# Head-interleaved column order for the q/k projection weights, rotary step and the DRAM staging of turned q/k operands

A Trainium2 kernel in raw Bass, reviewed for correctness before it was run.

## The reference

~~~python
import numpy as np
import jax
import jax.numpy as jnp
def _softmax(x, axis=-1):
    return jax.nn.softmax(x, axis=axis)
def _gelu(x):
    return jax.nn.gelu(x, approximate=True)
def _silu(x):
    return jax.nn.silu(x)
def _sigmoid(x):
    return jax.nn.sigmoid(x)
def _layernorm(x, axis=-1, eps=1e-05):
    m = jnp.mean(x, axis=axis, keepdims=True)
    v = jnp.var(x, axis=axis, keepdims=True)
    return (x - m) / jnp.sqrt(v + eps)
def _scatter_add(tgt, idx, src, axis=0):
    return tgt.at[idx].add(src)
def _segment_sum(src, seg, n):
    return jax.ops.segment_sum(src, seg, n)
kernel_name = 'mk_sandwich_d1_jaxref_r4_190b6e'
def setup_inputs(seed: int=0):
    np.random.seed(seed)
    _w = jnp.asarray
    def _L0_attn_setup():
        import jax, jax.numpy as jnp
        import numpy as np
        H = 16
        def rotate_half(x):
            x1 = x[..., ::2]
            x2 = x[..., 1::2]
            return jnp.concatenate((-x2, x1), axis=-1)
        def rope_cache(n, hd):
            freqs = 10000.0 ** (-jnp.arange(0, hd, 2, dtype=jnp.float32) / hd)
            angles = jnp.arange(n, dtype=jnp.float32)[:, None] * freqs
            sin = jnp.sin(angles)
            cos = jnp.cos(angles)
            sin = jnp.stack([sin, sin], axis=-1).reshape(n, hd)
            cos = jnp.stack([cos, cos], axis=-1).reshape(n, hd)
            return (sin, cos)
        key = jax.random.key(seed)
        k1, k2, k3 = jax.random.split(key, 3)
        dim, inner = (256, 256)
        x = jax.random.normal(k1, (2, 512, dim), dtype=jnp.float32)
        w_qkv = jax.random.normal(k2, (dim, 3 * inner), dtype=jnp.float32) * dim ** (-0.5)
        w_out = jax.random.normal(k3, (inner, dim), dtype=jnp.float32) * inner ** (-0.5)
        b_out = jnp.zeros((dim,), dtype=jnp.float32)
        return {'x': x, 'w_qkv': w_qkv, 'w_out': w_out, 'b_out': b_out}
    _L0_attn_in = _L0_attn_setup()
    def _L0_ffn_setup():
        import jax, jax.numpy as jnp
        import numpy as np
        TOP_K = 2
        key = jax.random.key(seed)
        ks = jax.random.split(key, 7)
        B, L, D, H, E, S = (2, 512, 256, 128, 16, 512)
        s = lambda fan_in: (1.0 / np.sqrt(fan_in)).astype(np.float32)
        return {'x': jax.random.normal(ks[0], (B, L, D), jnp.float32), 'gate_w': jax.random.normal(ks[1], (E, D), jnp.float32) * s(D), 'w1': jax.random.normal(ks[2], (E, H, D), jnp.float32) * s(D), 'w2': jax.random.normal(ks[3], (E, D, H), jnp.float32) * s(H), 'sfc1': jax.random.normal(ks[4], (S, D), jnp.float32) * s(D), 'sfc2': jax.random.normal(ks[5], (S, D), jnp.float32) * s(D), 'sfc3': jax.random.normal(ks[6], (D, S), jnp.float32) * s(S)}
    _L0_ffn_in = _L0_ffn_setup()
    _d = {'L0_attn_x': _L0_attn_in['x'], 'L0_attn_w_qkv': _L0_attn_in['w_qkv'], 'L0_attn_w_out': _L0_attn_in['w_out'], 'L0_attn_b_out': _L0_attn_in['b_out'], 'L0_ffn_gate_w': _L0_ffn_in['gate_w'], 'L0_ffn_w1': _L0_ffn_in['w1'], 'L0_ffn_w2': _L0_ffn_in['w2'], 'L0_ffn_sfc1': _L0_ffn_in['sfc1'], 'L0_ffn_sfc2': _L0_ffn_in['sfc2'], 'L0_ffn_sfc3': _L0_ffn_in['sfc3']}
    _x0 = _d['L0_attn_x']
    _d['L0_attn_x'] = jax.random.normal(jax.random.fold_in(jax.random.key(seed), 1), (8, 512, 256), dtype=_x0.dtype)
    del _x0
    return _d
def reference(L0_attn_x, L0_attn_w_qkv, L0_attn_w_out, L0_attn_b_out, L0_ffn_gate_w, L0_ffn_w1, L0_ffn_w2, L0_ffn_sfc1, L0_ffn_sfc2, L0_ffn_sfc3):
    def _L0_attn_ref(x, w_qkv, w_out, b_out):
        import jax, jax.numpy as jnp
        import numpy as np
        H = 16
        def rotate_half(x):
            x1 = x[..., ::2]
            x2 = x[..., 1::2]
            return jnp.concatenate((-x2, x1), axis=-1)
        def rope_cache(n, hd):
            freqs = 10000.0 ** (-jnp.arange(0, hd, 2, dtype=jnp.float32) / hd)
            angles = jnp.arange(n, dtype=jnp.float32)[:, None] * freqs
            sin = jnp.sin(angles)
            cos = jnp.cos(angles)
            sin = jnp.stack([sin, sin], axis=-1).reshape(n, hd)
            cos = jnp.stack([cos, cos], axis=-1).reshape(n, hd)
            return (sin, cos)
        b, n, dim = x.shape
        qkv = x @ w_qkv
        q, k, v = jnp.split(qkv, 3, axis=-1)
        heads = lambda t: t.reshape(b, n, H, -1).transpose(0, 2, 1, 3)
        q, k, v = (heads(q), heads(k), heads(v))
        hd = q.shape[-1]
        sin, cos = rope_cache(n, hd)
        q = q * cos + rotate_half(q) * sin
        k = k * cos + rotate_half(k) * sin
        scale = hd ** (-0.5)
        dots = jnp.einsum('bhid,bhjd->bhij', q, k) * scale
        attn = jax.nn.softmax(dots, axis=-1)
        out = jnp.einsum('bhij,bhjd->bhid', attn, v)
        out = out.transpose(0, 2, 1, 3).reshape(b, n, H * hd)
        return out @ w_out + b_out
    def _L0_ffn_ref(x, gate_w, w1, w2, sfc1, sfc2, sfc3):
        import jax, jax.numpy as jnp
        import numpy as np
        TOP_K = 2
        B, L, D = x.shape
        E = gate_w.shape[0]
        shared = jnp.einsum('bls,ds->bld', jax.nn.silu(jnp.einsum('bld,sd->bls', x, sfc1)) * jnp.einsum('bld,sd->bls', x, sfc2), sfc3)
        logits = jnp.einsum('bld,ed->ble', x, gate_w)
        top_w, top_idx = jax.lax.top_k(logits, TOP_K)
        top_w = jax.nn.softmax(top_w, axis=-1)
        xf = x.reshape(-1, D)
        T = xf.shape[0]
        idx = top_idx.reshape(T, TOP_K)
        wk = top_w.reshape(T, TOP_K)
        dispatch = jnp.zeros((T, E), xf.dtype).at[jnp.arange(T)[:, None], idx].add(wk)
        h = jax.nn.silu(jnp.einsum('td,ehd->teh', xf, w1))
        moe = jnp.einsum('teh,te,edh->td', h, dispatch, w2)
        return moe.reshape(B, L, D) + shared
    x = L0_attn_x
    x = x + _layernorm(_L0_attn_ref(_layernorm(x, axis=-1), L0_attn_w_qkv, L0_attn_w_out, L0_attn_b_out), axis=-1)
    x = x + _layernorm(_L0_ffn_ref(_layernorm(x, axis=-1), L0_ffn_gate_w, L0_ffn_w1, L0_ffn_w2, L0_ffn_sfc1, L0_ffn_sfc2, L0_ffn_sfc3), axis=-1)
    return x
_drawn_inputs = setup_inputs
def setup_inputs(seed=0):
    import zlib
    import numpy as np
    out = dict(_drawn_inputs(seed))
    spreads = {'L0_attn_b_out': (0.0, 0.1)}
    factors = {}
    for name, (base, spread) in spreads.items():
        noise = np.random.default_rng([zlib.crc32(name.encode()), seed]).standard_normal(out[name].shape)
        drawn = base * np.exp(spread * noise) if base else spread * noise
        out[name] = jnp.asarray(drawn.astype(out[name].dtype))
    for name, factor in factors.items():
        out[name] = (out[name] * factor).astype(out[name].dtype)
    return out
~~~

## The kernel before

This version passed the check below.

Parts that the change does not touch are left out, as marked.

~~~python
import math
import concourse.bass as bass
from concourse import mybir
from contextlib import ExitStack
B, N, D, H, HD = 8, 512, 256, 16, 16
P = 128
QT = N // P
DC = D // P
GH = 4
ROW = D + 2
PADS = 2 * B * N
NT = B * QT
E, HID = 16, 128
S = 512
SC = S // P
TILES = 2 * NT + E
REGION = NT * P + P
RECORDS = E * REGION + E * P
W1, W2 = 0, E * DC * HID
S1 = W2 + E * D
S2, S3 = S1 + DC * S, S1 + 2 * DC * S
ALL = S3 + SC * D
CHUNKS = ALL // N + 2
NG = H // GH
NGT = B * NG
EPS = 1e-5
# ... lines 27 to 30 left out
ALU = mybir.AluOpType
ACT = mybir.ActivationFunctionType
AX = mybir.AxisListType
def attention(nc, ctx, x_in, w_qkv, cos_in, sin_in, ident_in, turns, rows_in, split, later_weights, X, O_rows, ident, pad,
              banks, held_parts, qk, v_first, halves, norm_parts, ahead):
    def sb(name, shape, dt=F32):
        return ctx.enter_context(nc.sbuf_tensor(name, shape, dt))
    def sem(name):
        return ctx.enter_context(nc.semaphore(name))
# ... lines 40 to 47 left out
    O = O_rows[:, :, 0:D]
    qk_raw = [sb(f"qk_raw{i}", [P, 2 * D]) for i in range(2)]
    scratch = sb("scratch", [P, QT * D])
    xn = scratch[:, :].rearrange("p (t d) -> p t d", d=D)
    rope_a, rope_b = scratch[:, 0:2 * D], scratch[:, 2 * D:4 * D]
    v_aug = [v_first, sb("v_aug1", [P, QT, H, 2 * HD])]
    turned_hi = [sb(f"turned_hi{k}", [P, N], F32R) for k in "qk"]
    turned_lo = [sb(f"turned_lo{k}", [P, N], F32R) for k in "qk"]
    q_st = [sb(f"q_st{i}", [P, 4, N], F32R) for i in range(3)]
    k_st = [sb(f"k_st{i}", [P, 4, N], F32R) for i in range(3)]
    probs_all = sb("probs", [P, 4, 2, N])
    probs = [[probs_all[:, 2 * k + p, :, :] for p in range(2)] for k in range(2)]
    w_raw = probs_all[:, 0:2, :, :].rearrange("p a b n -> p (a b n)")[:, 0:DC * 3 * D].rearrange("p (c n) -> p c n", c=DC)
    turned = turns[0:4 * N, :].rearrange("(j k c p a) d -> j k c p (a d)", j=2, k=2, c=2, a=2)
    negmax = [sb(f"negmax{i}", [P, QT, GH]) for i in range(2)]
    parts = sb("parts", [P, GH, 2, QT])
    part_r = sb("part_r", [P, QT, GH], F32R)
    max_rows = sb("max_rows", [GH * 2 * QT, P], F32R)
    turned_av, o_blocks = sb("turned_av", [P, N]), sb("o_blocks", [P, N // 32, 32])
    rden = sb("rden", [P, N // 32])
    score, ring, av, misc = banks[0], banks[1:3], banks[3], banks[4]
    DOUBLE = NGT * 8 - 14
    def score_of(R):
        return ring[0] if R > DOUBLE and R % 2 else score
    held = sem("held")
    filled, x_first, x_second, x_third, x_rest, w_loaded, tables = (
# ... lines 74 to 90 left out
    FIRST_CHUNK = 2
    chunk_at = lambda G: G - FIRST_CHUNK if 0 <= G - FIRST_CHUNK < CHUNKS else None
    LEAD = 14
    ROUNDS = [(G, r) for G in range(-5, NGT) for r in range(8)]
    TAIL = [(NGT, r) for r in range(4)]
# ... lines 96 to 104 left out
    AHEAD_OF_ROUNDS = [
# ... lines 106 to 108 left out
    LAST_AHEAD = (-2, 3)
    FIRST_BY_VECTOR = (1, 2, 3)
    def copied(b, t):
        return b * QT + t + 1 - len(FIRST_BY_VECTOR) * min(b, 1)
    STEADY = {(0, 1): ("v", 4, 0), (0, 5): ("v", 4, 1), (0, 7): ("turn", 4, 0), (1, 1): ("turn", 3, 1), (1, 5): ("xt", 7, 0),
# ... lines 114 to 117 left out
            return ("m", G + 1, 0) if 0 <= G + 1 < NGT else None
        if (G % NG, r) not in STEADY:
            return None
        what, ahead, n = STEADY[G % NG, r]
        b = (G + ahead) // NG
        if not 1 <= b < B or b == 1 and what in ("xt", "qk"):
            return None
        return (what, 2 * b + n // 2, n % 2) if what == "turn" else (what, b, n)
    MISC = [(G, r, misc_at(G, r)) for G, r in ROUNDS if misc_at(G, r)]
    MISC_BEFORE = {now[2]: before[2] for before, now in zip(MISC, MISC[1:])}
    def number(Gn, p, t):
        return Gn * 8 + p * 4 + t
    def rope_products(engine, t, raw, a, b, done):
        heads = lambda x: x.rearrange("p (h d) -> p h d", d=HD)
        src = heads(raw)
        c = cos[:, t, :].unsqueeze(1).broadcast_to([P, 2 * H, HD])
        engine.tensor_tensor(heads(a), src, c, ALU.mult).then_inc(done, 1)
        for half in range(2):
            cols = slice(8 * half, 8 * half + 8)
            engine.tensor_tensor(heads(b)[:, :, cols], src[:, :, 1 - half::2],
                                 sin[:, t, cols].unsqueeze(1).broadcast_to([P, 2 * H, 8]), ALU.mult).then_inc(done, 1)
    def wait_placed(engine, J, kind):
        engine.wait_ge(placed[kind], 16 * 6 * (J + 1))
    def operands(G, p):
        return (st[G // 2 % 3][:, G % 2 * 2 + p, :] for st in (q_st, k_st))
    def norm_at(G):
        b = (G + 8) // NG
        return b if G % NG == 0 and 2 <= b < B else None
    def place(engine, J, kind):
        engine.wait_ge(stored[kind], 32 * (J + 1))
        if J >= 3:
            engine.wait_ge(sc_ps, (J - 3) * 32 + 32)
        st = (q_st, k_st)[kind][J % 3]
        for off, part in ((0, 0), (16, 1 - kind), (32, kind)):
            heads = turned[J % 2, kind, part].rearrange("(h a d) n -> a d h n", a=2, d=HD)
            for a in range(2):
                engine.dma_start(st[64 * a + off:64 * a + off + HD, :, :].bitcast(F32), heads[a]).then_inc(placed[kind], 16)
    def sync_engine(sp):
        sp.dma_start(X[:, 0:QT, :], x_v[:, 0:QT, :]).then_inc(x_first, 16)
        sp.dma_start(w_raw[:, :, :], w_v).then_inc(w_loaded, 16)
        sp.dma_start(ident[:, :], ident_in).then_inc(tables, 16)
        sp.dma_start(cos[:, :, :], cos_in.rearrange("(t p) d -> p t d", p=P)).then_inc(tables, 16)
        sp.dma_start(sin[:, :, :], sin_in.rearrange("(t p) d -> p t d", p=P)).then_inc(tables, 16)
        sp.dma_start(X[:, QT:2 * QT, :], x_v[:, QT:2 * QT, :]).then_inc(x_second, 16)
        experts_t, w_out, gate_t, b_out = later_weights
        split_v = split.rearrange("c p a k r -> c k p a r")
        def load_chunk(c):
            if c > 1:
                sp.wait_ge(chunk_out[c % 2], 32 * (c // 2))
            if c < CHUNKS - 2:
                sp.dma_start(chunk[c % 2], experts_t[:, c * N:(c + 1) * N]).then_inc(chunk_in[c % 2], 16)
            elif c == CHUNKS - 2:
                heads = w_out.rearrange("(a g d) f -> g a d f", a=2, d=HD)
                for g in range(GH):
                    sp.dma_start(chunk[c % 2][32 * g:32 * g + 32, :], heads[g]).then_inc(chunk_in[c % 2], 16)
            else:
                sp.dma_start(chunk[c % 2][:, 0:D], gate_t).then_inc(chunk_in[c % 2], 16)
                sp.dma_start(chunk[c % 2][:, D:2 * D], b_out[None, :].broadcast_to([P, D])).then_inc(chunk_in[c % 2], 16)
        def store_chunk(c):
            sp.wait_ge(chunk_low, c + 1)
            for k, src in enumerate((chunk_hi[c % 2].bitcast(F32), chunk[c % 2])):
                sp.dma_start(split_v[c, k], src.rearrange("p (a r) -> p a r", r=P)).then_inc(chunk_out[c % 2], 16)
        def store(J, kind):
            for part, (src, done) in enumerate(((turned_hi, high_done), (turned_lo, low_done))):
                sp.wait_ge(done, J * 2 + kind + 1)
                sp.dma_start(turned[J % 2, kind, part], src[kind][:, :].bitcast(F32)).then_inc(stored[kind], 16)
        def place_maxima(G):
            sp.wait_ge(mt_done, G + 1)
            for p in range(2):
                for a in range(2):
                    i = 2 * p + a
                    sp.dma_start(q_st[G // 2 % 3][64 * a + 48:64 * a + 50, G % 2 * 2 + p, :].bitcast(F32),
                                 max_rows[2 * QT * i:2 * QT * (i + 1), :].bitcast(F32)).then_inc(max_placed[G % 2], 16)
        sp.wait_ge(consts, 1)
        for i in range(3):
            for st, rows in ((q_st, zero_rows), (k_st, one_rows)):
                for a in range(2):
                    sp.dma_start(st[i][64 * a + 48:64 * a + 64, :, :].bitcast(F32),
                                 rows.unsqueeze(1).broadcast_to([HD, 4, N])).then_inc(rows_set, 16)
        sp.wait_ge(rows_set, 16 * 12)
        for b in range(2, 5):
            sp.dma_start(X[:, b * QT:(b + 1) * QT, :], x_v[:, b * QT:(b + 1) * QT, :]).then_inc(x_third, 16)
        for kind in range(2):
            store(0, kind)
        place(sp, 0, 0)
        for kind in range(2):
            store(1, kind)
        place(sp, 1, 0)
        wait_placed(sp, 0, 1)
        place(sp, 1, 1)
        for G in range(-1, NGT):
            turn, b = G % NG, (G + NG) // NG
            if turn == 1 and 1 <= b < B:
                store(2 * b, 1)
                place(sp, 2 * b, 0)
            if turn == 2 and 1 <= b < B:
                store(2 * b + 1, 0)
            if 0 <= G + 1 < NGT:
                place_maxima(G + 1)
            if G == -1:
                for b in range(5, B):
                    sp.dma_start(X[:, b * QT:(b + 1) * QT, :], x_v[:, b * QT:(b + 1) * QT, :]).then_inc(x_rest, 16)
            if turn == 1 and 1 <= b < B:
                place(sp, 2 * b, 1)
            if chunk_at(G - 1) is not None:
                store_chunk(chunk_at(G - 1))
            if chunk_at(G) is not None:
                load_chunk(chunk_at(G))
            if turn == 2 and 1 <= b < B:
                store(2 * b + 1, 1)
                place(sp, 2 * b + 1, 0)
                place(sp, 2 * b + 1, 1)
            if turn == 0 and 1 <= b < B:
                store(2 * b, 0)
            if G == NGT - 4:
                for i in range(2):
                    sp.wait_ge(chunk_out[i], 32 * (CHUNKS // 2))
                sp.wait_ge(v_ps, 2 * B)
                sp.wait_ge(turn_ps, 4 * B)
                sp.wait_ge(av_ps, (B - 1) * NG * QT)
                ahead["sync"](sp)
            if G == 0:
                sp.dma_start(rows_in[E * REGION:, :].rearrange("(s p) d -> p s d", p=P), pad[:, :].unsqueeze(1).broadcast_to([P, E, ROW])).then_inc(filled, 16)
        sp.wait_ge(filled, 16)
    def gpsimd_engine(pool):
        ahead["constants"]()
        nc.gpsimd.memset(pad[:, 0:D + 1], 0.0)
# ... lines 245 to 270 left out
        def max_split(Gn):
# ... lines 272 to 277 left out
            pool.wait_ge(nm_hi, Gn + 1)
            nc.gpsimd.tensor_copy(part(0), part_r[:, :, :].bitcast(F32)).then_inc(nm_done, 1)
            nc.gpsimd.tensor_tensor(part(1), maxima, part_r[:, :, :].bitcast(F32), ALU.subtract).then_inc(nm_done, 1)
        def chunk_rest(c):
            pool.wait_ge(chunk_high, c + 1)
            nc.gpsimd.tensor_tensor(chunk[c % 2], chunk[c % 2], chunk_hi[c % 2].bitcast(F32), ALU.subtract).then_inc(chunk_low, 1)
        pool.wait_ge(tables, 48)
        row_scale(0)
# ... lines 286 to 314 left out
    def scalar_engine(act):
        def a_job(b, what, n, bank=misc):
            if what == "xt":
                act.wait_ge(xt_ps, b * DC + n + 1)
                if b > 0 and n == 0:
                    act.wait_ge(v_ps, b * 2)
                nc.scalar.copy(xt_hi[:, n, :], bank[:, :]).then_inc(xth_done, 1)
            if what == "qk":
                act.wait_ge(qk_ps, b * QT + n + 1)
                if b * QT + n > 1:
                    act.wait_ge(qk_done, b * QT + n - 1)
                nc.scalar.copy(qk_raw[n % 2][:, :], bank[:, :]).then_inc(qk_out, 1)
            if what == "v":
                act.wait_ge(v_ps, b * 2 + n + 1)
                if b > 1 and n == 0:
                    act.wait_ge(av_ps, (b - 1) * NG * QT)
                nc.scalar.copy(v_aug[b % 2][:, 2 * n:2 * n + 2, :, 0:HD].rearrange("p t h d -> p (t h) d"),
                               bank[:, :].rearrange("p (h d) -> p h d", d=HD)).then_inc(v_done, 1)
        def turned_high(J, kind, bank=misc):
            act.wait_ge(turn_ps, J * 2 + kind + 1)
            if J > 0:
                act.wait_ge(stored[kind], 32 * J)
            nc.scalar.copy(turned_hi[kind][:, :], bank[:, :]).then_inc(high_done, 1)
        def misc_job(what, Gm, p):
            if what == "turn":
                turned_high(Gm, p)
            elif what == "m":
                act.wait_ge(mt_ps, Gm + 1)
                if Gm > 0:
                    act.wait_ge(max_placed[(Gm - 1) % 2], 64 * ((Gm - 1) // 2 + 1))
                nc.scalar.copy(max_rows[:, :], misc[0:GH * 2 * QT, 0:P]).then_inc(mt_done, 1)
            else:
                a_job(Gm, what, p)
        def operand_done():
            act.wait_ge(v_ps, 2 * B)
            act.wait_ge(o_done, 2 * DC)
        act.wait_ge(w_loaded, 16)
        nc.scalar.copy(w_hi[:, :, :], w_raw[:, :, :]).then_inc(w_hi_done, 1)
        act.wait_ge(ones_v, 1)
        for what, b, n, place_of in AHEAD_OF_ROUNDS[:-1]:
            if what == "turn":
                if (b, n) == (1, 0):
                    place(act, 0, 1)
                turned_high(b, n, places[place_of])
            elif what != "qk" or b > 0 or n not in FIRST_BY_VECTOR:
                a_job(b, what, n, places[place_of])
        for G, r in ROUNDS:
            if G >= 0:
                R = G * 8 + r
                before = G * QT + r // 2 - 1
                if before > 0:
                    act.wait_ge(av_ps, before)
                for a in range(2):
                    act.wait_ge(sc_ps, R * 2 + a + 1)
                    nc.scalar.activation(probs[r // 2 % 2][r % 2][:, a, :], score_of(R)[:, a, :], ACT.Exp,
                                         scale=HD ** -0.5).then_inc(exp_done, 1)
            if misc_at(G, r):
                misc_job(*misc_at(G, r))
# ... lines 373 to 375 left out
            if r == 2 and chunk_at(G - 1) is not None:
                c = chunk_at(G - 1)
                act.wait_ge(chunk_in[c % 2], 16 * (c // 2 + 1 + (0, 3, 1)[max(c - CHUNKS + 3, 0)]))
                nc.scalar.copy(chunk_hi[c % 2], chunk[c % 2]).then_inc(chunk_high, 1)
            ahead["scalar"](act, G, r, operand_done)
    def vector_engine(dve):
# ... lines 382 to 391 left out
        def norm_apply(b, t):
# ... lines 393 to 398 left out
            nc.vector.tensor_scalar(xn[:, t, :], X[:, b * QT + t, :], meanvar[:, t, 0:1], rstd[:, t:t + 1],
                                    ALU.subtract, ALU.mult).then_inc(xn_done, 1)
        def xt_low(b, c, bank=misc):
            dve.wait_ge(xth_done, b * DC + c + 1)
            nc.vector.tensor_tensor(xt_lo[:, c, :], bank[:, :], xt_hi[:, c, :].bitcast(F32),
                                    ALU.subtract).then_inc(xtl_done, 1)
        def turned_low(J, kind, bank=misc):
            dve.wait_ge(high_done, J * 2 + kind + 1)
            nc.vector.tensor_tensor(turned_lo[kind][:, :], bank[:, :], turned_hi[kind][:, :].bitcast(F32),
                                    ALU.subtract).then_inc(low_done, 1)
        def row_max(Gn, p, t):
            dve.wait_ge(nat_ps, number(Gn, p, t) + 1)
# ... lines 411 to 414 left out
        def turn_values(Gn):
# ... lines 416 to 419 left out
            dve.wait_ge(av_read, Gn + 1)
            nc.vector.reciprocal(rden[:, :], turned_av[:, HD::2 * HD]).then_inc(rden_done, 1)
        def normalise(Gn):
            half = Gn % 2
# ... lines 424 to 426 left out
            nc.vector.tensor_tensor(
                o_blocks[:, :, half * HD:(half + 1) * HD],
                turned_av[:, :].rearrange("p (q j) -> p q j", j=2 * HD)[:, :, 0:HD],
                rden[:, :].unsqueeze(2).broadcast_to([P, N // 32, HD]), ALU.mult).then_inc(on_done, 1)
        def turn_back(Gn):
            b, c = Gn // NG, Gn % NG // 2
            dve.wait_ge(on_done, Gn + 1)
            if Gn == NGT - NG + 1:
                dve.wait_ge(chunk_out[1], 32 * (CHUNKS // 2))
            nc.vector.transpose(turned_rows(O, b, c), o_blocks[:, :, :].rearrange("p (a q) j -> p a (q j)", a=2)).then_inc(o_done, 1)
        dve.wait_ge(x_first, 16)
        for t in range(QT):
            norm_stats(0, t)
        norm_aggregate(0)
        dve.wait_ge(w_hi_done, 1)
        nc.vector.tensor_tensor(w_lo[:, :, :], w_raw[:, :, :], w_hi[:, :, :].bitcast(F32),
                                ALU.subtract).then_inc(w_split, 1)
        for t in range(QT):
            norm_apply(0, t)
        for c in range(DC):
            xt_low(0, c, places[c])
        dve.wait_ge(x_second, 16)
        for t in range(QT):
            norm_stats(1, t)
        norm_aggregate(1)
        dve.wait_ge(tables, 48)
        for i, t in enumerate(FIRST_BY_VECTOR):
            dve.wait_ge(qk_ps, t + 1)
            if i > 1:
# ... lines 456 to 496 left out
    def tensor_engine(pe):
# ... lines 498 to 565 left out
        def scores(G, p, kt, a):
            R = G * 8 + kt * 2 + p
# ... lines 568 to 583 left out
            if kt == 0:
                pe.wait_ge(v_done, b * 2 + 1)
                if G == 0:
                    pe.wait_ge(qk_out, copied(1, 3))
                if G > 0:
                    pe.wait_ge(av_read, G)
            if kt == QT // 2:
                pe.wait_ge(v_done, b * 2 + 2)
            for i in range(GH):
                last = nc.tensor.matmul(av[32 * i:32 * i + 32, :], v_aug[b % 2][:, kt, g * GH + i, :],
                                        probs[kt % 2][i // 2][:, i % 2, :], start=kt == 0, stop=kt == QT - 1)
            last.then_inc(av_ps, 1)
        pe.wait_ge(w_hi_done, 1)
        pe.wait_ge(tables, 48)
        pe.wait_ge(xn_done, QT)
        def job_ahead(what, b, n, place_of):
            if what == "qk" and b == 0 and n == 0:
                pe.wait_ge(w_split, 1)
            if what == "xt" and b == 1:
                pe.wait_ge(v_done, n + 1)
            if what == "turn":
                turn_job(b, n, places[place_of])
            else:
                a_job(b, what, n, places[place_of])
        for job in AHEAD_OF_ROUNDS[:-1]:
            job_ahead(*job)
        for G, r in ROUNDS:
            if 0 <= G < NGT:
                scores(G, r % 2, r // 2, 0)
            if natural_at(G, r):
# ... lines 614 to 620 left out
            if (G, r) == LAST_AHEAD:
                job_ahead(*AHEAD_OF_ROUNDS[-1])
            ahead["tensor"](pe, G, r, lambda: pe.wait_ge(max_done, NGT * 8))
        attend(NGT - 1, QT - 1)
    return sync_engine, gpsimd_engine, scalar_engine, vector_engine, tensor_engine
# ... lines 626 to 647 left out
def feed_forward(nc, ctx, iota_in, upper_in, split, rows_in, rows_out, out, X, O_rows, ident, pad, before):
    def sb(name, shape, dt=F32):
        return ctx.enter_context(nc.sbuf_tensor(name, shape, dt))
    def sem(name):
        return ctx.enter_context(nc.semaphore(name))
    def live(b):
        return 0 <= b < B
    O = O_rows[:, :, 0:D]
# ... lines 656 to 663 left out
    with ExitStack() as for_attention:
        qk = [for_attention.enter_context(nc.sbuf_tensor(f"qk{i}", [P, QT, 2 * D], F32)) for i in range(2)]
        v_first = for_attention.enter_context(nc.sbuf_tensor("v_aug0", [P, QT, H, 2 * HD], F32))
    shared = sb("shared", [P, (ALL - S1) // P, 2, P], F32R)
    wide_bank = lambda name: ctx.enter_context(nc.psum_tensor(name, [P, 2, N], F32))
    banks = [wide_bank("scores"), wide_bank("ring0"), wide_bank("ring1")]
    banks += [ctx.enter_context(nc.psum_tensor(x, [P, N], F32)) for x in ("av", "misc")]
# ... lines 671 to 676 left out
    split_v = split.rearrange("c p a k r -> p c a k r")
    def part(T, c0, n):
        return [T[:, c0 // P:(c0 + n) // P, k, :].rearrange("p a r -> p (a r)") if n == P else
                T[:, c0 // P:(c0 + n) // P, k, :] for k in range(2)]
# ... lines 681 to 686 left out
    ROWS = [0, 2, 4, 6, 7, 1, 3, 5]
    EARLY = 5
# ... lines 689 to 696 left out
    WO, GW, BIAS = 0, DC * D, DC * D + DC * P
    LAST = B + 1
# ... lines 699 to 703 left out
    RING = {job: n for n, job in enumerate(ring_jobs())}
    RING_AT = ring_jobs()
# ... lines 706 to 711 left out
    def early(m):
        return 0 <= m < EARLY * SC
    def operand_free(engine, b):
        if b == B - 1:
            engine.wait_ge(proj_s, 2 * B)
        else:
            if b > 1:
                engine.wait_ge(gate_s, b - 1)
            if b % 2 == 0 and b > 0:
                engine.wait_ge(g_s, b // 2 * SC)
    def ring_free(pe, job):
        n = RING[job]
# ... lines 724 to 780 left out
    def rows_high(act, b):
        if not live(b):
            return
        if b > 0:
            act.wait_ge(proj_s, 2 * b)
        nc.scalar.copy(projected_rows(0), operand_rows(b)).then_inc(oh_s, 1)
    def rows_low(dve, b):
        if not live(b):
            return
        dve.wait_ge(oh_s, b + 1)
        nc.vector.tensor_tensor(projected_rows(1), operand_rows(b), projected_rows(0).bitcast(F32), ALU.subtract).then_inc(ol_s, 1)
    def high(act, b):
        for c in range(DC):
            act.wait_ge(xt_s, b * DC + c + 1)
            if c == 0:
                operand_free(act, b)
            nc.scalar.copy(operand(b)[0][:, c, :], ring_of(("xt", b, c))[:, :]).then_inc(xh_s, 1)
    def second_norm(act, s):
        act.wait_ge(nmr_s, 2 * s + 2)
# ... lines 800 to 802 left out
    def low(dve, b):
        hi, lo = operand(b)
        for c in range(DC):
            dve.wait_ge(xh_s, b * DC + c + 1)
            nc.vector.tensor_tensor(lo[:, c, :], ring_of(("xt", b, c))[:, :], hi[:, c, :].bitcast(F32), ALU.subtract).then_inc(xl_s, 1)
    def statistics(dve, s, i, source, to):
        n = 2 * s + i
# ... lines 810 to 823 left out
    def residual_rows(dve, s):
        dve.wait_ge(pow_s, s + 1)
        for t in range(QT):
            nc.vector.scalar_tensor_tensor(X[:, s * QT + t, :], bank_y[t // 2][:, t % 2 * D:(t % 2 + 1) * D], rstd[:, t:t + 1],
                                           X[:, s * QT + t, :], ALU.mult, ALU.add).then_inc(z1_s, 1)
        nc.vector.tensor_tensor(shift[:, s * QT:(s + 1) * QT], meanvar[0][:, :, 0], rstd[:, :], ALU.mult).then_inc(nmr_s, 1)
    def second_statistics(dve, s):
        dve.wait_ge(z1_s, (s + 1) * QT)
# ... lines 832 to 834 left out
    def scale_of_mean(dve, s):
# ... lines 836 to 838 left out
        nc.vector.scalar_tensor_tensor(nmr[:, :], meanvar[1][:, :, 0], -1.0, result[:, 0, :],
                                       ALU.mult, ALU.mult).then_inc(nmr_s, 1)
    def ahead_sync(sp):
        sp.dma_start(small.rearrange("p (c a) k r -> p c a k r", a=SC).bitcast(F32), split_v[:, CHUNKS - 2:CHUNKS]).then_inc(small_in, 16)
# ... lines 843 to 854 left out
    def ahead_scalar(act, G, r, operand_done):
        if (G, r) == (NGT - 3, 5):
            operand_done()
            nc.scalar.copy(ident_r[:, :], ident[:, :]).then_inc(masks, 1)
            rows_high(act, 0)
        if (G, r) == (NGT - 1, 1):
# ... lines 861 to 883 left out
    with ExitStack() as sub:
        sbt = lambda name, shape, dt=F32: sub.enter_context(nc.sbuf_tensor("a_" + name, shape, dt))
# ... lines 886 to 967 left out
        def scalar(act):
# ... lines 969 to 973 left out
            def hidden(m):
                act.wait_ge(h_s, m + 1)
                if m > 1:
                    act.wait_ge(y_s, m - 1)
                nc.scalar.copy(h_hi[m % 2][:, :], silu[m % 2][:, :]).then_inc(hh_s, 1)
            def keep(i):
                b = ROWS[i]
                act.wait_ge(y_s, i * SC + SC)
                for h in range(2):
                    act.wait_ge(first_rows[h], 32 * (b + 1))
                    act.wait_ge(copied[h], 32 * (b + 1))
                    at = b * QT + 2 * h
                    nc.scalar.copy(O[:, at:at + 2, :], bank_s[h][:, :].rearrange("p (t d) -> p t d", d=D)).then_inc(kept_s, 1)
            def logits_out(b):
                act.wait_ge(gate_s, b + 1)
                if b > 0:
                    act.wait_ge(lg_s, b)
                nc.scalar.copy(lt[:, :], ring_of(("gate", b, 0))[0:E, :]).then_inc(lt_s, 1)
            second_norm(act, 0)
            act.wait_ge(consts_in, 32)
            nc.scalar.copy(upper_r[:, :], upper[:, :]).then_inc(masks, 1)
            nc.scalar.activation(ones_r[:, :], upper[:, :], ACT.Copy, scale=0.0, bias=1.0).then_inc(masks, 1)
            for s in range(1, LAST + 1):
# ... lines 997 to 1018 left out
        def vector(dve):
            def multiply(m):
                dve.wait_ge(silu_s, m + 1)
                dve.wait_ge(g_s, m + 1)
                nc.vector.tensor_tensor(silu[m % 2][:, :], silu[m % 2][:, :], bank_g[:, :], ALU.mult).then_inc(h_s, 1)
            def hidden_low(m):
                dve.wait_ge(hh_s, m + 1)
                nc.vector.tensor_tensor(h_lo[m % 2][:, :], silu[m % 2][:, :], h_hi[m % 2][:, :].bitcast(F32), ALU.subtract).then_inc(hl_s, 1)
            def best_two(b):
                bank_l = ring_of(("l", b, 0))
# ... lines 1029 to 1034 left out
                dve.wait_ge(ratio_s, b + 1)
                nc.vector.tensor_tensor(power[:, 1, :], top[:, :, 1], top[:, :, 0], ALU.subtract).then_inc(gap_s, 1)
                for t in range(QT):
                    last = nc.vector.max_index(topi[:, t, :], top[:, t, :], bank_l[:, t * E:(t + 1) * E])
# ... lines 1039 to 1059 left out
            def two_weights(b):
# ... lines 1061 to 1065 left out
                dve.wait_ge(inverse_s, b + 1)
                nc.vector.tensor_tensor(second, result[:, 1, :], first, ALU.mult).then_inc(wts_s, 1)
            def slot_rows(b):
                if not live(b):
# ... lines 1070 to 1072 left out
                nc.vector.tensor_tensor(chosen[:, :, :].rearrange("p (t k) e -> p t k e", k=2),
                                        hot[b % 2][:, :, :].rearrange("p (t k) e -> p t k e", k=2),
                                        rank.unsqueeze(2).broadcast_to([P, QT, 2, E]), ALU.mult).then_inc(table_s, 1)
                dve.wait_ge(table_s, 2 * b + 1)
                nc.vector.tensor_reduce(slots[:, :], chosen[:, :, :], AX.X, ALU.add).then_inc(table_s, 1)
                dve.wait_ge(table_s, 2 * b + 2)
                nc.vector.scalar_tensor_tensor(tiles(slots_i, b).rearrange("p t k -> p (t k)"), ids[:, :, :].rearrange("p t k -> p (t k)"), float(REGION),
                                               slots[:, :], ALU.mult, ALU.add).then_inc(slot_s, 1)
            chain = [0]
            def after(instruction):
# ... lines 1083 to 1085 left out
            def counts():
                dve.wait_ge(total_s, 1)
                after(nc.vector.tensor_copy(total[:, :], ring_of(("total", 0, 0))[:, 0:E]))
                nc.vector.scalar_tensor_tensor(counts_i[:, :], iota[0:1, :], float(REGION), total[0:1, :], ALU.mult, ALU.add).then_inc(counts_s, 1)
            def ends():
                after(nc.vector.tensor_tensor(wide[:, :, :], total[:, :].unsqueeze(2).broadcast_to([P, E, NT]),
# ... lines 1092 to 1098 left out
            def owners():
# ... lines 1100 to 1103 left out
                after(nc.vector.tensor_reduce(passed_sum[:, :], passed[:, :, :], AX.X, ALU.add))
                nc.vector.tensor_scalar(owner[:, 0:1], passed_sum[:, 0:1], float(E - 1), float(D // P), ALU.min, ALU.mult).then_inc(table_s, 1)
                nc.vector.scalar_tensor_tensor(owner[:, 1:2], step, float(P), passed_sum[:, 1:2], ALU.mult, ALU.add).then_inc(table_s, 1)
            def tables():
                dve.wait_ge(turned_s, 1)
# ... lines 1109 to 1151 left out
        def tensor(pe):
            def gate(b):
# ... lines 1154 to 1157 left out
                ring_free(pe, ("gate", b, 0))
                products(nc, ring_of(("gate", b, 0))[:, :], [(part(small, GW + c * P, P), (hi[:, c, :], lo[:, c, :])) for c in range(DC)]).then_inc(gate_s, 1)
            def logits(b):
                if not live(b):
# ... lines 1162 to 1181 left out
            def first(m):
# ... lines 1183 to 1188 left out
                if m > 0:
                    pe.wait_ge(silu_s, m)
                products(nc, bank_a[:, :], [(weight(S1 + c * S + n * P, P), turned[c]) for c in range(DC)]).then_inc(a_s, 1)
                if m > 0:
                    pe.wait_ge(h_s, m)
                products(nc, bank_g[:, :], [(weight(S2 + c * S + n * P, P), turned[c]) for c in range(DC)]).then_inc(g_s, 1)
            def second(m):
                if not early(m):
# ... lines 1197 to 1234 left out
    with ExitStack() as sub:
        sbt = lambda name, shape, dt=F32: sub.enter_context(nc.sbuf_tensor("m_" + name, shape, dt))
        msem = lambda name: sub.enter_context(nc.semaphore("m_" + name))
        PAIRS = TILES // 2
        LOADS, HELD = 9, 4
# ... lines 1240 to 1264 left out
        X_AHEAD, SILU_LAG, TURN_LAG, OUT_LAG = 1, 1, 2, 3
        STEPS = range(-X_AHEAD, PAIRS + OUT_LAG + 1)
        M0, M1 = EARLY * SC, B * SC
        NORM_AT = {M0 + q: j for j, q in enumerate((3, 4, 5, 6, 7, 8, 9))}
        ADDED, PLAIN, AHEAD = B - 2, 2, 6
# ... lines 1270 to 1272 left out
        def sends(i):
            return 32 * len(range(i, PAIRS, LOADS))
        def all_sent(engine):
            for i in range(LOADS):
                engine.wait_ge(sent[i], sends(i))
        def sync(sp):
            AT = 16
# ... lines 1280 to 1331 left out
        def scalar(act):
            def high(i):
                for c in range(DC):
                    act.wait_ge(tr_s, (i - EARLY) * DC + c + 1)
                    act.wait_ge(g_s, i * SC)
                    nc.scalar.copy(t_hi[:, c, :], bank_t[c][:, :]).then_inc(hi_s, 1)
            def silus(m):
                act.wait_ge(a_s, m + 1)
                act.wait_ge(hl_s, m - 1)
                nc.scalar.activation(silu[m % 2][:, :], bank_a[m % 2][:, :], ACT.Silu).then_inc(silu_s, 1)
            def hidden(m):
                act.wait_ge(h_s, m + 1)
                act.wait_ge(y_s, m - 1)
                act.wait_ge(mh_s, PAIRS)
                nc.scalar.copy(h_hi[m % 2][:, :], silu[m % 2][:, :]).then_inc(hh_s, 1)
            def keep(i):
                act.wait_ge(y_s, i * SC + SC)
                for h in range(2):
                    at = ROWS[i] * QT + 2 * h
                    nc.scalar.copy(O[:, at:at + 2, :], bank_y[h][:, :].rearrange("p (t d) -> p t d", d=D)).then_inc(kept_s, 1)
            def normalise(j):
                act.wait_ge(nmr_s, 2 * B + j + 1)
# ... lines 1354 to 1356 left out
            for s in STEPS:
                x, i, t, o = s + X_AHEAD, s - SILU_LAG, s - TURN_LAG, s - OUT_LAG - 1
                if of(x):
                    act.wait_ge(xt_s, x + 1)
                    if x > 1:
                        act.wait_ge(mh_s, x - 1)
                    nc.scalar.copy(x_hi[x % 2], bank_x[x % 2]).then_inc(xhi_s, 1)
                if of(t):
                    act.wait_ge(gt_s, t + 1)
                    if t > 1:
                        act.wait_ge(my_s, t - 1)
                    nc.scalar.copy(g_hi[t % 2][:, :, :], bank_gt[t % 2]).then_inc(ghi_s, 1)
                if of(i):
                    act.wait_ge(pre_s, i + 1)
# ... lines 1371 to 1394 left out
        def vector(dve):
            def low(i):
                for c in range(DC):
                    dve.wait_ge(hi_s, (i - EARLY) * DC + c + 1)
                    nc.vector.tensor_tensor(t_lo[:, c, :], bank_t[c][:, :], t_hi[:, c, :].bitcast(F32), ALU.subtract).then_inc(lo_s, 1)
            def multiply(m):
                dve.wait_ge(silu_s, m + 1)
                dve.wait_ge(g_s, m + 1)
                nc.vector.tensor_tensor(silu[m % 2][:, :], silu[m % 2][:, :], bank_g[m % 2][:, :], ALU.mult).then_inc(h_s, 1)
            def hidden_low(m):
                dve.wait_ge(hh_s, m + 1)
                nc.vector.tensor_tensor(h_lo[m % 2][:, :], silu[m % 2][:, :], h_hi[m % 2][:, :].bitcast(F32), ALU.subtract).then_inc(hl_s, 1)
            def whole(j):
                if j < PLAIN:
# ... lines 1409 to 1436 left out
            def scale_of_mean(j):
# ... lines 1438 to 1440 left out
                nc.vector.scalar_tensor_tensor(nmr[j % 2][:, :], meanvar[j % 2][:, :, 0], -1.0, rstd[j % 2][:, :],
                                               ALU.mult, ALU.mult).then_inc(shifted, 1)
                dve.wait_ge(shifted, j + 1)
                nc.vector.tensor_tensor(nmr[j % 2][:, :], nmr[j % 2][:, :], shift[:, ROWS[j] * QT:(ROWS[j] + 1) * QT], ALU.subtract).then_inc(nmr_s, 1)
# ... lines 1445 to 1483 left out
        def tensor(pe):
            AT = 16
# ... lines 1486 to 1572 left out
def transformer_layer(nc, x, w_qkv, w_out, b_out, gate_t, experts_t, cos, sin, ident_in, iota,
                      upper, steps, rows128, rows_in, rows_out, out):
    with ExitStack() as ctx:
        X = ctx.enter_context(nc.sbuf_tensor("X", [P, NT, D], F32))
        O_rows = ctx.enter_context(nc.sbuf_tensor("O", [P, NT, ROW], F32))
        pad = ctx.enter_context(nc.sbuf_tensor("pad", [P, ROW], F32))
        ident = ctx.enter_context(nc.sbuf_tensor("identity", [P, P], F32))
        records = nc.dram_tensor("records", (RECORDS, ROW), F32, kind="Internal").ap()
        split = nc.dram_tensor("split", (CHUNKS, P, SC, 2, P), F32, kind="Internal").ap()
# ... lines 1582 to 1589 left out
def kernel(L0_attn_x, L0_attn_w_qkv, L0_attn_w_out, L0_attn_b_out, L0_ffn_gate_w, L0_ffn_w1, L0_ffn_w2,
# ... lines 1591 to 1605 left out
    inputs = {
# ... lines 1607 to 1620 left out
        "rows128": np.tile(np.arange(NT, dtype=np.float32) * P, (P, 1)),
        "iota": np.tile(np.arange(E, dtype=np.float32), (P, 1)),
    }
    nc = bacc.Bacc("TRN2", target_bir_lowering=False, num_devices=1)
    aps = {k: nc.dram_tensor("in_" + k, a.shape, mybir.dt.from_np(a.dtype), kind="ExternalInput").ap()
           for k, a in inputs.items()}
    out = nc.dram_tensor("out", (B, N, D), F32, kind="ExternalOutput").ap()
    rows_in, rows_out = (nc.dram_tensor(name, (TILES * P, D), F32, kind="Internal").ap() for name in ("rows_in", "rows_out"))
# ... lines 1629 to 1632 left out
~~~

## The change

The change permutes the q and k columns of the projection weights as they are split into high and low parts, so that a turned 128-row chunk is ordered (pair half, feature, pair) instead of (pair, pair half, feature). The DRAM staging area gains a third copy, so one contiguous 48-partition block per half can be loaded into `q_st`/`k_st`. Each `place` then needs two DMAs instead of six, while each `store` needs three instead of two. The rotary products follow the new column order, and the q placement of each batch's first half is issued right after its store.

~~~diff
--- before.py
+++ after.py
@@ -57,9 +57,9 @@
     k_st = [sb(f"k_st{i}", [P, 4, N], F32R) for i in range(3)]
     probs_all = sb("probs", [P, 4, 2, N])
     probs = [[probs_all[:, 2 * k + p, :, :] for p in range(2)] for k in range(2)]
     w_raw = probs_all[:, 0:2, :, :].rearrange("p a b n -> p (a b n)")[:, 0:DC * 3 * D].rearrange("p (c n) -> p c n", c=DC)
-    turned = turns[0:4 * N, :].rearrange("(j k c p a) d -> j k c p (a d)", j=2, k=2, c=2, a=2)
+    turned = turns[0:6 * N, :].rearrange("(j k a c x s) d -> j k a c x (s d)", j=2, k=2, a=2, c=3, s=2)
     negmax = [sb(f"negmax{i}", [P, QT, GH]) for i in range(2)]
     parts = sb("parts", [P, GH, 2, QT])
     part_r = sb("part_r", [P, QT, GH], F32R)
     max_rows = sb("max_rows", [GH * 2 * QT, P], F32R)
@@ -126,33 +126,35 @@
     MISC = [(G, r, misc_at(G, r)) for G, r in ROUNDS if misc_at(G, r)]
     MISC_BEFORE = {now[2]: before[2] for before, now in zip(MISC, MISC[1:])}
     def number(Gn, p, t):
         return Gn * 8 + p * 4 + t
+    placed_columns = lambda T, c: T[:, c, 0:2 * D].rearrange("p (k x h) -> p k x h", x=2 * HD, h=GH)
+    weight_pieces = [((lambda T, c=c: placed_columns(T, c)), w_raw[:, c, 0:2 * D].rearrange("p (k h x) -> p k x h", h=GH, x=2 * HD),
+                      placed_columns(w_hi, c).bitcast(F32)) for c in range(DC)]
+    weight_pieces.append((lambda T: T[:, :, 2 * D:3 * D], w_raw[:, :, 2 * D:3 * D], w_hi[:, :, 2 * D:3 * D].bitcast(F32)))
     def rope_products(engine, t, raw, a, b, done):
-        heads = lambda x: x.rearrange("p (h d) -> p h d", d=HD)
+        heads = lambda x: x.rearrange("p (k d h) -> p k d h", d=HD, h=GH)
         src = heads(raw)
-        c = cos[:, t, :].unsqueeze(1).broadcast_to([P, 2 * H, HD])
-        engine.tensor_tensor(heads(a), src, c, ALU.mult).then_inc(done, 1)
+        table = lambda x: x.unsqueeze(1).unsqueeze(3).broadcast_to([P, 2 * H // GH, x.shape[1], GH])
+        engine.tensor_tensor(heads(a), src, table(cos[:, t, :]), ALU.mult).then_inc(done, 1)
         for half in range(2):
             cols = slice(8 * half, 8 * half + 8)
-            engine.tensor_tensor(heads(b)[:, :, cols], src[:, :, 1 - half::2],
-                                 sin[:, t, cols].unsqueeze(1).broadcast_to([P, 2 * H, 8]), ALU.mult).then_inc(done, 1)
+            engine.tensor_tensor(heads(b)[:, :, cols], src[:, :, 1 - half::2], table(sin[:, t, cols]), ALU.mult).then_inc(done, 1)
     def wait_placed(engine, J, kind):
-        engine.wait_ge(placed[kind], 16 * 6 * (J + 1))
+        engine.wait_ge(placed[kind], 16 * 2 * (J + 1))
     def operands(G, p):
         return (st[G // 2 % 3][:, G % 2 * 2 + p, :] for st in (q_st, k_st))
     def norm_at(G):
         b = (G + 8) // NG
         return b if G % NG == 0 and 2 <= b < B else None
     def place(engine, J, kind):
-        engine.wait_ge(stored[kind], 32 * (J + 1))
+        engine.wait_ge(stored[kind], 48 * (J + 1))
         if J >= 3:
             engine.wait_ge(sc_ps, (J - 3) * 32 + 32)
         st = (q_st, k_st)[kind][J % 3]
-        for off, part in ((0, 0), (16, 1 - kind), (32, kind)):
-            heads = turned[J % 2, kind, part].rearrange("(h a d) n -> a d h n", a=2, d=HD)
-            for a in range(2):
-                engine.dma_start(st[64 * a + off:64 * a + off + HD, :, :].bitcast(F32), heads[a]).then_inc(placed[kind], 16)
+        for a in range(2):
+            engine.dma_start(st[64 * a:64 * a + 48, :, :].bitcast(F32),
+                             turned[J % 2, kind, a].rearrange("c (d h) n -> (c d) (h n)", h=4)).then_inc(placed[kind], 16)
     def sync_engine(sp):
         sp.dma_start(X[:, 0:QT, :], x_v[:, 0:QT, :]).then_inc(x_first, 16)
         sp.dma_start(w_raw[:, :, :], w_v).then_inc(w_loaded, 16)
         sp.dma_start(ident[:, :], ident_in).then_inc(tables, 16)
@@ -179,9 +181,10 @@
                 sp.dma_start(split_v[c, k], src.rearrange("p (a r) -> p a r", r=P)).then_inc(chunk_out[c % 2], 16)
         def store(J, kind):
             for part, (src, done) in enumerate(((turned_hi, high_done), (turned_lo, low_done))):
                 sp.wait_ge(done, J * 2 + kind + 1)
-                sp.dma_start(turned[J % 2, kind, part], src[kind][:, :].bitcast(F32)).then_inc(stored[kind], 16)
+                for c in [c for c in range(3) if (0, 1 - kind, kind)[c] == part]:
+                    sp.dma_start(turned[J % 2, kind, :, c], src[kind][:, :].bitcast(F32)).then_inc(stored[kind], 16)
         def place_maxima(G):
             sp.wait_ge(mt_done, G + 1)
             for p in range(2):
                 for a in range(2):
@@ -208,9 +211,8 @@
         for G in range(-1, NGT):
             turn, b = G % NG, (G + NG) // NG
             if turn == 1 and 1 <= b < B:
                 store(2 * b, 1)
-                place(sp, 2 * b, 0)
             if turn == 2 and 1 <= b < B:
                 store(2 * b + 1, 0)
             if 0 <= G + 1 < NGT:
                 place_maxima(G + 1)
@@ -228,8 +230,9 @@
                 place(sp, 2 * b + 1, 0)
                 place(sp, 2 * b + 1, 1)
             if turn == 0 and 1 <= b < B:
                 store(2 * b, 0)
+                place(sp, 2 * b, 0)
             if G == NGT - 4:
                 for i in range(2):
                     sp.wait_ge(chunk_out[i], 32 * (CHUNKS // 2))
                 sp.wait_ge(v_ps, 2 * B)
@@ -332,9 +335,9 @@
                                bank[:, :].rearrange("p (h d) -> p h d", d=HD)).then_inc(v_done, 1)
         def turned_high(J, kind, bank=misc):
             act.wait_ge(turn_ps, J * 2 + kind + 1)
             if J > 0:
-                act.wait_ge(stored[kind], 32 * J)
+                act.wait_ge(stored[kind], 48 * J)
             nc.scalar.copy(turned_hi[kind][:, :], bank[:, :]).then_inc(high_done, 1)
         def misc_job(what, Gm, p):
             if what == "turn":
                 turned_high(Gm, p)
@@ -348,9 +351,10 @@
         def operand_done():
             act.wait_ge(v_ps, 2 * B)
             act.wait_ge(o_done, 2 * DC)
         act.wait_ge(w_loaded, 16)
-        nc.scalar.copy(w_hi[:, :, :], w_raw[:, :, :]).then_inc(w_hi_done, 1)
+        for out, raw, _ in weight_pieces:
+            nc.scalar.copy(out(w_hi), raw).then_inc(w_hi_done, 1)
         act.wait_ge(ones_v, 1)
         for what, b, n, place_of in AHEAD_OF_ROUNDS[:-1]:
             if what == "turn":
                 if (b, n) == (1, 0):
@@ -437,11 +441,11 @@
         dve.wait_ge(x_first, 16)
         for t in range(QT):
             norm_stats(0, t)
         norm_aggregate(0)
-        dve.wait_ge(w_hi_done, 1)
-        nc.vector.tensor_tensor(w_lo[:, :, :], w_raw[:, :, :], w_hi[:, :, :].bitcast(F32),
-                                ALU.subtract).then_inc(w_split, 1)
+        dve.wait_ge(w_hi_done, DC + 1)
+        for out, raw, high in weight_pieces:
+            nc.vector.tensor_tensor(out(w_lo), raw, high, ALU.subtract).then_inc(w_split, 1)
         for t in range(QT):
             norm_apply(0, t)
         for c in range(DC):
             xt_low(0, c, places[c])
@@ -592,14 +596,14 @@
             for i in range(GH):
                 last = nc.tensor.matmul(av[32 * i:32 * i + 32, :], v_aug[b % 2][:, kt, g * GH + i, :],
                                         probs[kt % 2][i // 2][:, i % 2, :], start=kt == 0, stop=kt == QT - 1)
             last.then_inc(av_ps, 1)
-        pe.wait_ge(w_hi_done, 1)
+        pe.wait_ge(w_hi_done, DC + 1)
         pe.wait_ge(tables, 48)
         pe.wait_ge(xn_done, QT)
         def job_ahead(what, b, n, place_of):
             if what == "qk" and b == 0 and n == 0:
-                pe.wait_ge(w_split, 1)
+                pe.wait_ge(w_split, DC + 1)
             if what == "xt" and b == 1:
                 pe.wait_ge(v_done, n + 1)
             if what == "turn":
                 turn_job(b, n, places[place_of])
~~~

## The check

The check is the build for the chip, then a run in the instruction-level simulator with its race detector on. The run must end, and the outputs must be finite and agree with the reference within bounds. The ways it can end:

A. it passes
B. a data race: two accesses to the same memory (SBUF, PSUM or DRAM) that nothing orders, a PSUM bank conflict among them
C. a semaphore race: a wait that different increments can meet, or an increment or clear that is not ordered with a wait and can change what the wait sees
D. deadlock or hang: instructions wait on each other for ever, whether the build finds the cycle, the simulator stops, or the run times out
E. NaN or inf turns up in an output or on the way
F. wrong values: finite, but they differ from the reference by more than the check allows
G. a read of memory that was never written or still holds another tile's data, or an access out of bounds
H. the build refuses the kernel: no space, an operand or instruction that the hardware rules do not allow, or a check of the builder such as low-precision accumulation
I. the chip stops the program with an error

## The review, before the run

**Column permutation.** Old column `k*128 + h*32 + a*16 + d` moves to `k*128 + a*64 + d*4 + h`. This follows from `"p (k h x) -> p k x h"` on `w_raw` against `"p (k x h) -> p k x h"` on `w_hi`/`w_lo`, with k=4, x=32, h=4. The old `place` read row `h*32+a*16+d` into partition `64a+off+d`, slot h. The new one reads row `64a+4d+h` through `"c (d h) n -> (c d) (h n)"` into `64a+16c+d`, slot h. It is the same head and feature at the same place, so `operands(G, p)` and the maxima rows stay valid. V columns `2*D:3*D` are not permuted. The three pieces cover all of `[P, 2, 768]` without overlap.

**Rotary.** `"p (k d h) -> p k d h"` gives [128, 8, 16, 4]. The tables broadcast to [P, 8, 16, 4] and [P, 8, 8, 4]. Odd features still feed the first half and even features the second. Each operand has three free dimensions; `slot_rows` already gives VectorE such a pattern with a stride-0 middle. The ScalarE weight copy now also has three.

**Staging area.** 6*512 = 3072 rows over 2·2·2·3·2 leaves x=64, and `(s d)` is 512 wide. The merge `(c d)` is legal, because the stride of c is 64·512 = 16·(4·512). `turns` needs 3072 rows of 256. Its call is not shown, but `rows_in`/`rows_out` have 10240 and `out` has 4096. Copies by c are (0, 1-kind, kind), the old offset table.

**DMA shapes.** `store` writes [2,64,512] in DRAM from [128,512] in SBUF. The passing version already sends `heads[g]` ([2,16,512], rows not mergeable) into a 32-partition SBUF slice, and [8,128] `max_rows` into [2,512]. Unequal shapes are therefore accepted.

**`stored`.** Kind 0 sends high twice and low once; so does kind 1. That is 48 per J. `place` waits `48 * (J + 1)` and `turned_high` waits `48 * J`. The low tile's reuse is covered through `high_done`, since ScalarE has already waited for all three DMAs.

**`placed`.** There are two DMAs per call, 32 per J, and `wait_placed` uses `16 * 2 * (J + 1)`.

**`w_hi_done`, `w_split`.** Each has three increments, and the visible waits are all `DC + 1`. `probs` overwrites `w_raw` only after score matmuls, which follow the PE's wait for `w_split`.

**Moved `place(sp, 2 * b, 0)`.** This place deserves the least trust. DMAs in flight on one semaphore do not complete in issue order (the Trainium skill, "DMA: Bandwidth & Descriptors"), so J=2b must not start before the wait for J=2b-1 has passed.

The preceding `store(2b, 0)` waits for the turn at `(0, 7)` of G=4b-4. With `LEAD = 14`, natural scores of group 4b-2 start at round 8(4b-2)-14, which is (4b-4, 2). PE must have passed `wait_placed` for J=2b-1 there, five rounds earlier.

The buffer `q_st[2b % 3]` last served J=2b-3. The `sc_ps` wait is 16(4b-4), meaning all scores through G=4b-5. PE issued those before that turn, so the wait adds no cycle. For b=1, J=2 is a fresh buffer.

The placement covers partitions 64a to 64a+47, and maxima use 64a+48 and 64a+49.

**DRAM reuse.** `store(2b, kind)` overwrites what `place(2b-2, kind)` read. PE waited for that placement from (4b-6, 2), before the new turn. `store(2b+1, kind)` follows the wait at (4b-4, 2) in the same way.

**Deadlock.** Besides the `sc_ps` wait, the earlier placement adds only a wait on SP's own finished stores before the next loop trip.

**Numerics.** The permutation is exact, and the order of the 64 contraction rows is unchanged.

What remains is unseen: an old count on `stored`, `w_hi_done` or `w_split` in a hidden line, or an access-pattern limit on the ScalarE copy.

A 0.87, B 0.03, C 0.02, D 0.02, E 0.005, F 0.02, G 0.005, H 0.025, I 0.005

Forecast: A

## The result

The version failed with a semaphore race.

~~~text
SemaphoreRace: SP (I-99) increments semaphore 211:placedq from 32 to 48 and is not ordered after PE (I-4116)'s wait for it >= 32, which can be met by SP (I-86) (incremented it to 16), SP (I-87) (incremented it to 32) and also by SP (I-87) (incremented it to 32) and this update: on hardware the wait may pass after either.
~~~

## The repair

A later version passed the same check. Against the failing version:

~~~diff
--- before.py
+++ after.py
@@ -142,18 +142,20 @@
     def wait_placed(engine, J, kind):
         engine.wait_ge(placed[kind], 16 * 2 * (J + 1))
     def operands(G, p):
         return (st[G // 2 % 3][:, G % 2 * 2 + p, :] for st in (q_st, k_st))
     def norm_at(G):
         b = (G + 8) // NG
         return b if G % NG == 0 and 2 <= b < B else None
     def place(engine, J, kind):
         engine.wait_ge(stored[kind], 48 * (J + 1))
+        if J > 0:
+            wait_placed(engine, J - 1, kind)
         if J >= 3:
             engine.wait_ge(sc_ps, (J - 3) * 32 + 32)
         st = (q_st, k_st)[kind][J % 3]
         for a in range(2):
             engine.dma_start(st[64 * a:64 * a + 48, :, :].bitcast(F32),
                              turned[J % 2, kind, a].rearrange("c (d h) n -> (c d) (h n)", h=4)).then_inc(placed[kind], 16)
     def sync_engine(sp):
         sp.dma_start(X[:, 0:QT, :], x_v[:, 0:QT, :]).then_inc(x_first, 16)
         sp.dma_start(w_raw[:, :, :], w_v).then_inc(w_loaded, 16)
@@ -199,21 +201,20 @@
                                  rows.unsqueeze(1).broadcast_to([HD, 4, N])).then_inc(rows_set, 16)
         sp.wait_ge(rows_set, 16 * 12)
         for b in range(2, 5):
             sp.dma_start(X[:, b * QT:(b + 1) * QT, :], x_v[:, b * QT:(b + 1) * QT, :]).then_inc(x_third, 16)
         for kind in range(2):
             store(0, kind)
         place(sp, 0, 0)
         for kind in range(2):
             store(1, kind)
-        place(sp, 1, 0)
-        wait_placed(sp, 0, 1)
-        place(sp, 1, 1)
+        for kind in range(2):
+            place(sp, 1, kind)
         for G in range(-1, NGT):
             turn, b = G % NG, (G + NG) // NG
             if turn == 1 and 1 <= b < B:
                 store(2 * b, 1)
             if turn == 2 and 1 <= b < B:
                 store(2 * b + 1, 0)
             if 0 <= G + 1 < NGT:
                 place_maxima(G + 1)
             if G == -1:
~~~

## Which parts matter

Each of these was run through the same check:

- only the part of the repair at lines 151 to 151 (from `if J >= 3:`) of the failing version: passed the check
- only the part of the repair at lines 208 to 210 (from `place(sp, 1, 0)`) of the failing version: failed with a semaphore race, as before

## Why

**What the message names.** A wait for `placed[0]` at 32 is `wait_placed` with J=0 (`16 * 2 * (J + 1)`). I-86 and I-87 take it to 16 and 32, so they are the two DMAs of `place(sp, 0, 0)`.

After them SP issues `store(1, 0)`, which is two waits and three DMAs, then `store(1, 1)`, which is the same. That is I-88 to I-97, counting each wait as one instruction. The `stored` wait of `place(sp, 1, 0)` is I-98 and its first DMA is I-99. This agrees with the step from 32 to 48.

**The race.** Both calls raise one semaphore, and no line between them on SP waits for `placed[0]`:

`place(sp, 0, 0)` … `place(sp, 1, 0)`

Only kind 1 has such a line, `wait_placed(sp, 0, 1)`. I-99 can therefore count towards 32 in place of I-86. PE's wait for the first operands could then pass with part of `q_st[0]` missing.

**Why it is new.** The version before issued these calls in the same order and passed. The likely difference is the shape of the store; this is inference, and no run isolates it.

The Trainium skill (DMA: Bandwidth & Descriptors) says an HWDGE copy uses the largest k ≤ 16 engines that divides the slowest non-1 dimension of both sides. It also says the semaphore write lands only after earlier writes of that engine.

Before, a store went from [128, 512] to [128, 512], so k was 16. Waiting for `stored[0]` at 64 then covered all sixteen engines, and with them the earlier writes of `place(sp, 0, 0)`.

The new destination `turned[J % 2, kind, :, c]` is [2, 64, 512]. Its outer step is 3·64·512, so the two outer dimensions do not merge. The slowest dimensions are 2 and 128, so k is 2 if the instruction carries these shapes as written. Waiting for `stored[0]` at 96 now covers two engines. The 48-partition placement uses sixteen, so fourteen of them are left unordered. An order that nobody had written as a wait went away.

**The repair.** The lines that cure it are in `place`:

`if J > 0:` / `wait_placed(engine, J - 1, kind)`

The issuing engine now sees the full count for J-1 before it issues J. When the DMA that was I-99 starts, 32 has been reached by the two DMAs of J=0 alone. It need not come after PE's wait, because that wait can now be met in one way only. This part alone passed. It is a real cure, since the two placements are no longer in flight together on one count.

The part at lines 208 to 210 folds the two placements of J=1 into a loop and drops `wait_placed(sp, 0, 1)`. Alone it failed as before, for it adds no wait on `placed[0]`. With the wait inside `place`, the dropped line would be redundant.

**Not settled.** PE's waiting line is among those left out, so which round I-4116 belongs to is not shown. Later pairs, such as `place(sp, 2 * b, 0)` and `place(sp, 2 * b + 1, 0)`, may or may not have raced too: the tool reports one pair, and the repair covers every J. No run kept the new layout with a 16-engine store, or moved only the `place(sp, 2 * b, 0)` call back (both not run).

## On a chip

It could do harm: PE could pass the wait while one engine's share of `q_st[0]` has not landed, and read old or unwritten operand rows. The Trainium skill (DMA: Bandwidth & Descriptors) reports such stale reads on trn2 when two DMAs in flight share a semaphore. How often it would happen here is not shown, as the J=1 placement starts only after further turns and stores.

## The review in hindsight

The review named the right hazard, then applied it to one call only: "so J=2b must not start before the wait for J=2b-1 has passed." With `1 <= b < B` that leaves out J=1 after J=0, and every J=2b+1 after J=2b. For those pairs the `placed` paragraph checked only the totals, "32 per J". The start-up lines were printed: `place(sp, 0, 0)`, two stores, `place(sp, 1, 0)`, with a wait between placements for kind 1 alone. Asking what kept the first two q placements apart would have led to the `stored` wait as the candidate to examine.

The second slip is to stop at "Unequal shapes are therefore accepted.", which the build bore out. The [2, 64, 512] destination was judged for legality only. Applying the engine-count rule to 2 and 128 gives k = 2, and the `stored` wait then says nothing of fourteen engines of the earlier placement.

The column permutation, the store and weight counts, and the finding of no deadlock raised no complaint in the repaired version, which keeps them all.

## What to carry to other kernels

When a change reshapes a DMA, recompute how many engines it uses from the slowest dimension of both sides. A completion wait on a narrow HWDGE DMA does not show that an earlier wide one on the same queue has finished. When a semaphore is raised by successive rounds of DMAs, look for an explicit wait on the previous round's full count before the next is issued. Check the start-up rounds as well as the steady loop, and the calls the change did not touch.
